# A change to a kernel

A Trainium2 kernel in raw Bass. Each change is traced through the code before it is run; then its result is given, and at the end why.

## The inputs

From the reference program:

~~~python
kernel_name = 'mk_flamingo_gated_d1_seqx_r2_4d1db9'
~~~

The reference program's inputs, by name, type and shape:

~~~text
x: float32 [8, 512, 512]
ctx_1024: float32 [8, 512, 512]
g_xattn: float32 [1]
g_ffn: float32 [1]
L0_xattn_Wq: float32 [512, 512]
L0_xattn_bq: float32 [512]
L0_xattn_Wk: float32 [512, 512]
L0_xattn_bk: float32 [512]
L0_xattn_Wv: float32 [512, 512]
L0_xattn_bv: float32 [512]
L0_xattn_Wo: float32 [512, 512]
L0_xattn_bo: float32 [512]
L0_ffn_Wr: float32 [512, 8]
L0_ffn_br: float32 [8]
L0_ffn_W1: float32 [8, 512, 2048]
L0_ffn_b1: float32 [8, 2048]
L0_ffn_W2: float32 [8, 2048, 512]
L0_ffn_b2: float32 [8, 512]
~~~

## The kernel

This version passes the check below. Parts that the changes do not touch are left out, as marked.

~~~python
import math
from contextlib import ExitStack
import concourse.bass as bass
from concourse import mybir
B, S, D = 8, 512, 512
H, HD = 16, 32
E, F = 8, 2048
N = B * S
CAP = math.ceil(1.2 * N / E)
P = 128
KT = D // P
NT = N // P
NG = H // 4
MT = F // P
C = 5
CP = CAP // C
assert C * CP == CAP and CP <= P
EPS = 1e-5
SX = 16.0
SW = 256.0
SQ = 16.0
SA = 64.0
f32, f16, bf16, i32 = mybir.dt.float32, mybir.dt.float16, mybir.dt.bfloat16, mybir.dt.int32
ALU = mybir.AluOpType
ACT = mybir.ActivationFunctionType
AX = mybir.AxisListType
VP = 5
# ... lines 28 to 49 left out
class Banks:
    def __init__(self):
        self.before, self.per, self.at = [0] * 8, [0] * 8, {}
# ... lines 53 to 55 left out
    def close(self, rounds):
        before, per, at = self.before, self.per, self.at
        self.before = [b + rounds * p for b, p in zip(before, per)]
# ... lines 59 to 63 left out
def layer_kernel(nc, x, ctx_in, g_x, g_f, Wq, bq, Wk, bk, Wv, bv, Wo, bo, Wr, br, W1, b1, W2, b2, out):
    x2_split = nc.dram_tensor("x2_split", (N, 2 * D), f16, kind="Internal").ap()
    qk_rows = nc.dram_tensor("qk_rows", (2, KT, 2, P, S), f16, kind="Internal").ap()
# ... lines 67 to 72 left out
    with stack:
        def sem(name):
            return stack.enter_context(nc.semaphore(name))
        def holder(es):
            return lambda name, shape, dt: es.enter_context(nc.sbuf_tensor(name, shape, dt))
        keep = holder(stack)
        ident = keep("ident", [P, P], f32)
        lg = keep("lg", [P, B + 1, KT * E], f32)
# ... lines 81 to 86 stand in the diff
        ones32 = sb("ones32", [P, 32], f32)
        wT = sb("wT", [P, 4, 2, KT, D], f16)
        bias_rows = sb("bias_rows", [12, P], f32)
# ... lines 90 to 123 left out
        w1 = sb("w1", [P, 2, KT, F], f16)
        w2 = sb("w2", [P, 2, MT, D], f16)
        stage = sb("stage", [P, 2, F], f32)
        xg = sb("xg", [CP, C, 2 * D], f16)
        xgT = sb("xgT", [P, 2, KT, CAP], f16)
# ... lines 129 to 134 left out
        ident16 = sb("ident16", [P, P], f16)
        hot = sb("hot", [P, NT, CP], bf16)
        iota_p = sb("iota_p", [P, CP], bf16)
        slot_p = sb("slot_p", [P, E, NT], f32)
        c_of = sb("c_of", [P, E, NT], f32)
        parts = sb("parts", [P, E, NT, VP], bf16)
# ... lines 141 to 144 left out
        by_tile = sb("by_tile", [P, CP], f32)
        select = sb("select", [P, 2 * C], f32)
        group = sb("group", [P, VW], f32)
        idx_new = sb("idx_new", [CP, C], i32)
        idx_now = sb("idx_now", [CP, C], i32)
        gate_new = sb("gate_new", [CP, C], f32)
# ... lines 151 to 176 stand in the diff
        banks = Banks()
        RING = (0, 1, 2, 4)
# ... lines 179 to 227 left out
        post = banks.close(1)
# ... lines 229 to 252 left out
        wr_zero, pick_ready = sem("wr_zero"), sem("pick_ready")
        k_ones = sem("k_ones")
        consts_ready, ident_zero = sem("consts_ready"), sem("ident_zero")
# ... lines 256 to 268 left out
        max_hi, max_split, mrow_ready = sem("max_hi"), sem("max_split"), sem("mrow_ready")
        mrow_in = [sem(f"mrow_in{g}") for g in range(NG)]
        pv_done = sem("pv_done")
        osum_ready, rinv_done, norm_done, a32_ready, a_hi, a_ready = (
            sem(n) for n in ("osum_ready", "rinv_done", "norm_done", "a32_ready", "a_hi", "a_ready"))
        xres_biased, x1_stored = sem("xres_biased"), sem("x1_stored")
# ... lines 275 to 285 stand in the diff
        xg_in, xgT_full, xgT_read = sem("xg_in"), sem("xgT_full"), sem("xgT_read")
        h_full, h_read, h_hi, h_ready = (sem(n) for n in ("h_full", "h_read", "h_hi", "h_ready"))
        y_full, b2_in, y_biased, y_ready, y_added = (sem(n) for n in ("y_full", "b2_in", "y_biased", "y_ready", "y_added"))
# ... lines 289 to 294 left out
        def stack_heads(eng, b, i):
# ... lines 296 to 300 left out
            for rows, part in enumerate(ROWS[n]):
                src = qk_rows[n, m, ("hi", "lo").index(part)].rearrange("(j d) s -> d j s", j=4)
                eng.dma_start(stk[32 * rows:32 * rows + 32, n, 4 * m:4 * m + 4, :], src).then_inc(stk_in[m], 16)
        def heads_stacked(eng, n):
            for i in range(NQ):
                eng.wait_ge(qk_out[i], 16 * n)
        def attention_over(eng):
# ... lines 308 to 313 stand in the diff
        @block.sync
        def _(sp):
            sp.dma_start(xin[:, :, :], x_b[0]).then_inc(x_in, 16)
# ... lines 317 to 344 left out
            def batch(b, first, last):
# ... lines 346 to 354 left out
                for g in range(NG):
                    sp.wait_ge(mrow_ready, NG * b + g + 1)
                    rows = stk[96:98, 0, 4 * g:4 * g + 4, :].rearrange("o h (t a q) -> o (h t) a q", t=KT, a=4)
# ... lines 358 to 375 left out
            sp.dma_start(b1_rows[:, :], b1.rearrange("e (m p) -> (e m) p", p=P)).then_inc(b1_in, 16)
            def chunk(n, i, src, parts):
                if not (isinstance(n, int) and n < 2):
                    sp.wait_ge(chunk_split, 4 * n - 4)
                dst = stage[:, i % 2, :].rearrange("p (k d) -> p k d", k=parts)
                sp.dma_start(dst, src.rearrange("(k p) d -> p k d", p=P)).then_inc(chunk_in[i % 2], 16)
# ... lines 382 to 388 stand in the diff
                    if i == 1:
                        sp.wait_ge(y_biased, C * e)
                        sp.dma_start(b2b[:, :], b2[bass.ds(e, 1), :].to_broadcast((CP, D))).then_inc(b2_in, 16)
                if not last:
                    w1_chunks(e + 1)
# ... lines 394 to 398 left out
        def _(pool):
            g = nc.gpsimd
            g.memset(ident[:, :], 0.0).then_inc(ident_zero, 1)
            g.memset(ones32[:, :], 1.0).then_inc(consts_ready, 1)
            g.memset(minus_half[:, :], -0.5).then_inc(consts_ready, 1)
            g.memset(x2n[:, :, :], 0.0).then_inc(consts_ready, 1)
            pool.wait_ge(ident_zero, 1)
            g.affine_select(out=ident[:, :], in_=ident[:, :], compare_op=ALU.not_equal, fill=1.0, base=0,
# ... lines 407 to 413 stand in the diff
                g.tensor_scalar(var_eps[:, which, tt:tt + 1], mv[:, which, tt, 1:2], EPS, 1.0 / SX ** 2,
                                ALU.add, ALU.mult).then_inc(ln_var[which], 1)
                pool.wait_ge(ln_var[which], n + 1)
                g.tensor_tensor(rstd[:, which, tt:tt + 1], var_eps[:, which, tt:tt + 1], minus_half[:, :],
# ... lines 418 to 423 stand in the diff
                    if i in (0, 2) and not first:
                        for tt in (i, i + 1):
# ... lines 426 to 447 left out
                for gr in range(NG):
# ... lines 449 to 454 left out
                    g.tensor_tensor(aT[:, 1, gr, :], a32[:, :], aT[:, 0, gr, :], ALU.subtract).then_inc(a_ready, 1)
            batch(0, True, False)
            with pool.Fori(1, B - 1) as b:
                batch(b, False, False)
            batch(B - 1, False, True)
            for tt in range(KT):
# ... lines 461 to 518 stand in the diff
                    gather(e + 1)
                for c in range(C):
# ... lines 521 to 533 left out
        def _(act):
# ... lines 535 to 555 left out
            def router_copy(where, b, slot):
                def rows():
                    for kt in range(KT):
                        ps, read = filled(act, where, ("x2T", kt), b)
                        s.activation(x2nT[:, kt, :], ps, ACT.Copy).then_inc(read, 1)
                def parts():
                    ps, read = filled(act, where, "lg_parts", b)
                    s.activation(lg_parts[:, :], ps, ACT.Copy).then_inc(read, 1)
                def logits():
                    ps, read = filled(act, where, "lg", b)
                    settle(act)
                    s.activation(lg[:, slot, :], ps[:, 0:KT * E], ACT.Copy).then_inc(read, 1)
                return rows, parts, logits
            def batch(b, last):
# ... lines 570 to 587 left out
                for t in range(SLOTS + 1):
# ... lines 589 to 600 left out
                    for hf in range(2):
                        if 0 <= u < UNITS:
# ... lines 603 to 605 left out
                            s.activation(pt[:, (2 * u + hf) % 4, :, :], psum[:, bank:bank + 2, :], ACT.Exp,
                                         scale=1.0 / (math.sqrt(HD) * SQ * SQ)).then_inc(read, 1)
# ... lines 608 to 615 left out
                    if t in GROUP_NORM:
                        gr = GROUP_NORM.index(t)
                        act.wait_ge(norm_done, NG * b + gr + 1)
                        s.activation(aT[:, 0, gr, :], t32[:, :], ACT.Identity, scale=SA,
                                     bias=bias[:, 8 + gr:9 + gr]).then_inc(a_hi, 1)
            batch(0, False)
# ... lines 622 to 646 stand in the diff
                    act.wait_ge(h_ready, MT * e + max(m - 3, 0))
                    for ch, (c0, c1) in enumerate(CHUNKS):
                        act.wait_ge(h_full, 2 * MT * e + 2 * m + ch + 1)
                        settle(act)
                        s.activation(h32[:, m % 4, c0:c1], psum[:, (2 * m + ch) % 4, 0:c1 - c0], ACT.Silu,
                                     scale=1.0 / (SX * SW), bias=b1c[:, e, m:m + 1]).then_inc(h_read, 1)
# ... lines 653 to 665 left out
        def _(dve):
# ... lines 667 to 670 left out
            def norm_stats(which, tt, n, src):
                v.bn_stats(stats[:, which, tt, :], src).then_inc(ln_stats[which], 1)
                dve.wait_ge(ln_stats[which], n + 1)
                settle(dve)
                v.bn_aggr(mv[:, which, tt, :], stats[:, which, tt, :]).then_inc(ln_mv[which], 1)
            def normalise(which, tt, n, src, dst, done):
# ... lines 677 to 682 stand in the diff
                    norm_stats(0, tt, tt, xin[:, tt, :])
                if tt > 0:
                    normalise(0, tt - 1, tt - 1, xin[:, tt - 1, :], xn[:, tt - 1, :], xn_ready)
            def inputs_split(b, n, kt):
                if not (isinstance(b, int) and b == 0):
# ... lines 688 to 704 left out
            def batch(b, last):
# ... lines 706 to 710 left out
                def reciprocals(g, quarters):
                    if g < NG - 1:
                        dve.wait_ge(osum_ready, (NG - 1) * b + g + 1)
                        sums = osum[:, g % 2, 1, :]
                    else:
                        dve.wait_ge(pv_done, UNITS * b + UNITS)
                        dve.wait_ge(norm_done, NG * b + g)
                        sums = psum[:, 7, :]
                    for i in quarters:
                        v.reciprocal(osum[:, g % 2, 1, i * P:(i + 1) * P], sums[:, i * P:(i + 1) * P]).then_inc(rinv_done, 1)
                for t in range(SLOTS + 1):
                    maxima(t, (0, 1))
                    if t % 4 == 0 and 4 <= t <= UNITS:
# ... lines 724 to 726 left out
                        best = mx[:, 16 * g:16 * g + 16]
# ... lines 728 to 763 left out
                for tt in range(KT):
# ... lines 765 to 767 left out
                    v.tensor_tensor(x2hl[:, tt, D:2 * D], x2n[:, tt, :], x2hl[:, tt, 0:D],
                                    ALU.subtract).then_inc(x2hl_ready, 1)
            batch(0, False)
            with dve.Fori(1, B - 1) as b:
                batch(b, False)
# ... lines 773 to 881 stand in the diff
                v.tensor_tensor(mask_e[:, :, :], c_of[:, n, :].rearrange("p (t o) -> p t o", o=1).to_broadcast((P, NT, C)),
                                c_row[:, :].rearrange("p (o c) -> p o c", o=1).to_broadcast((P, NT, C)),
                                ALU.is_equal).then_inc(val_ready, 1)
                dve.wait_ge(val_ready, 3 * n + 2)
                v.tensor_tensor(val_e[:, :, 0:VP * C].rearrange("p t (k c) -> p t k c", c=C),
                                mask_e[:, :, :].rearrange("p t (o c) -> p t o c", o=1).to_broadcast((P, NT, VP, C)),
                                parts[:, n, :, :].rearrange("p t (k o) -> p t k o", o=1).to_broadcast((P, NT, VP, C)),
                                ALU.mult).then_inc(val_ready, 1)
            def hot_rows(t):
                v.tensor_scalar(hot[:, t, :], iota_p[:, :], p_e[:, t:t + 1], None, ALU.is_equal).then_inc(hot_ready, 1)
            def copy_table(n):
                dve.wait_ge(tab_summed, n + 1)
                dve.wait_ge(tab_full, n)
                v.tensor_copy(by_tile[:, :], psum[:, 5, 0:CP]).then_inc(tab_copied, 1)
# ... lines 896 to 902 stand in the diff
                if q == 0:
                    dve.wait_ge(chunk_hi, n + 1)
# ... lines 905 to 921 stand in the diff
            def expert(e, more):
                for m in range(MT):
                    dve.wait_ge(h_hi, MT * e + m + 1)
                    v.tensor_tensor(hT[:, 1, m, :], h32[:, m % 4, :], hT[:, 0, m, :], ALU.subtract).then_inc(h_ready, 1)
# ... lines 926 to 964 left out
        def _(pe):
            t_ = nc.tensor
# ... lines 967 to 1002 left out
                def parts():
                    bank_of = [where(("x2T", kt), b)[0] for kt in range(KT)]
                    for kt in (kt for kt in range(KT) if bank_of[kt] not in bank_of[kt + 1:]):
                        copied(pe, where, ("x2T", kt), b)
                    dst, full = claim(pe, where, "lg_parts", b)
                    for kt in range(KT):
                        last = t_.matmul(dst[32 * kt:32 * kt + 32, :], wr[:, kt, :], x2nT[:, kt, :], start=True, stop=True)
                    last.then_inc(full, 1)
# ... lines 1011 to 1147 left out
            batch(B - 1, True)
            rows, parts, logits = router(post, 0, KT * B)
            rows()
            parts()
            logits()
# ... lines 1153 to 1170 stand in the diff
                    pe.wait_ge(y_biased, C * n - C)
                for t in range(NT):
# ... lines 1173 to 1175 left out
                    mm = t_.matmul(psum[32 * j:32 * j + 32, 5, 0:CP], val_e[:, t, :], hot[:, t, :],
                                   start=(t < 4), stop=(t >= NT - 4))
                mm.then_inc(tab_summed, 1)
            def select_slots(n):
                pe.wait_ge(tab_copied, n + 1)
# ... lines 1181 to 1189 stand in the diff
                last.then_inc(xgT_full, 1)
# ... lines 1191 to 1198 stand in the diff
                        pe.wait_ge(xgT_read, 8 * e + 8)
                    for ch in range(2):
# ... lines 1201 to 1218 left out
                for c in range(C):
# ... lines 1220 to 1226 left out
                    for k in range(MT):
# ... lines 1228 to 1233 left out
                        if not last and c >= 1 and k == MT // 2:
                            rows_in(e + 1, 2 * c - 2)
                            rows_in(e + 1, 2 * c - 1)
                    mm.then_inc(y_full, 1)
            expert(0, False)
            with pe.Fori(1, E - 1) as e:
                expert(e, False)
# ... lines 1241 to 1253 stand in the diff
def kernel(**inputs):
    import numpy as _np
# ... lines 1256 to 1268 left out
~~~

## The check

Each version is built for the chip and then run in the instruction-level simulator with its race detector on. The run must end, and the outputs must be finite and agree with the reference within bounds. A version can fail by a data race, a semaphore race, a deadlock, NaN or inf, wrong values, a read of memory that it has not written, or a refusal by the build. The simulator fills memory that was never written with NaN and refuses most reads of bytes that still belong to an earlier tile.

## Change 1, to the kernel above

~~~diff
--- before.py
+++ after.py
@@ -81,6 +81,11 @@
         brb = keep("brb", [P, E], f32)
         first8 = keep("first8", [P, E], f32)
         tgf = keep("tgf", [P, 2], f32)
+        col_no = keep("col_no", [P, 4], i32)
+        bits = keep("bits", [P, ROUNDS, 4], i32)
+        expert_of = keep("expert_of", [P, E], f32)
+        same_e = keep("same_e", [P, P], bf16)
+        rows_above = keep("rows_above", [P, P], bf16)
         psum = stack.enter_context(nc.psum_tensor("psum", [P, 8, 512], f32))
         att = ExitStack()
         sb = holder(att)
@@ -151,26 +156,26 @@
         gate_now = sb("gate_now", [CP, C], f32)
         routing = ExitStack()
         sr = holder(routing)
-        names = "prob hot1 score hot2 g cmp gt inc before pos".split()
-        r = {n: sr("r_" + n, [P, E * NT], f32) for n in names}
-        r.update({n: sr("r_" + n, [P, E * NT], bf16) for n in ("eq", "keep")})
-        rs = {n: sr("rs_" + n, [P, NT], f32) for n in "m1 z rz p1 s1 p2 s2".split()}
-        tri = sr("tri", [P, P], bf16)
-        ones = sr("ones", [P, P], bf16)
-        tok = sr("tok", [P, NT], f32)
+        names = "d prob hot1 score hot2 g gs".split()
+        r = {n: sr("r_" + n, [P, NT * E], f32) for n in names}
+        rs = {n: sr("rs_" + n, [P, NT], f32) for n in "m1 z rz s1 m2 s2".split()}
         tile_no = sr("tile_no", [P, NT], f32)
         row_no = sr("row_no", [P, NT], f32)
-        reset = sr("reset", [P, E * NT], f32)
-        tau = sr("tau", [P, E], i32)
-        cmp3 = sr("cmp3", [P, 3, E, NT], f32)
-        cand = sr("cand", [P, 3, E], i32)
-        bits_i = sr("bits_i", [P, 3, E], i32)
-        bit_f = sr("bit_f", [P, 3, E], f32)
-        reach = sr("reach", [P, 3, E], f32)
-        add_i = sr("add_i", [P, E], i32)
-        cnt3 = sr("cnt3", [P, 3 * E], bf16)
-        cnt = sr("cnt", [P, E], bf16)
-        room = sr("room", [P, E], f32)
+        reached = sr("reached", [P, 2 * P], bf16)
+        cand = sr("cand", [P, 2, 4], i32)
+        next_cand = sr("next_cand", [P, 4, 4], i32)
+        chosen = sr("chosen", [P, 4, 4], f32)
+        cnt = sr("cnt", [P, 4], bf16)
+        tau = sr("tau", [P, 1], f32)
+        totals = sr("totals", [P, 4], bf16)
+        first_kept = sr("first_kept", [P, 4], f32)
+        room = sr("room", [P, 1], f32)
+        marks = sr("marks", [P, 4, P + 1], f32)
+        running = sr("running", [P, 4, P + 1], f32)
+        restart = sr("restart", [P, 4, P + 1], f32)
+        kept_before = sr("kept_before", [P, 2, P + 1], f32)
+        kept = sr("kept", [P, 2, P], f32)
+        pos = sr("pos", [P, 2, P], f32)
         routing.close()
         hT = sb("hT", [P, 2, MT, CAP], f16)
         ffn.close()
@@ -275,11 +280,16 @@
         x2_hi, x2hl_ready, x2_stored = sem("x2_hi"), sem("x2hl_ready"), sem("x2_stored")
         b1_in = sem("b1_in")
         r_in, r_consts, r_step, r_tanh, r_exp = (sem(n) for n in ("r_in", "r_consts", "r_step", "r_tanh", "r_exp"))
-        r_sum, cnt_ready, cnt_summed, bit_step = (sem(n) for n in ("r_sum", "cnt_ready", "cnt_summed", "bit_step"))
+        bits_ready, masks_ready = sem("bits_ready"), sem("masks_ready")
+        gT_full, cnt_ready, cnt_summed, next_ready, round_step = (
+            sem(n) for n in ("gT_full", "cnt_ready", "cnt_summed", "next_ready", "round_step"))
+        marks_ready, rows_summed, kept_step, pos_full = (
+            sem(n) for n in ("marks_ready", "rows_summed", "kept_step", "pos_full"))
+        parts_ready, parts_left = sem("parts_ready"), sem("parts_left")
+        xg_first = [sem(f"xg_first{c}") for c in range(C)]
         chunk_in = [sem(f"chunk_in{i}") for i in range(2)]
-        chunk_hi, stage_scaled = sem("chunk_hi"), sem("stage_scaled")
+        chunk_hi = sem("chunk_hi")
         chunk_split = sem("chunk_split")
-        gate_step = sem("gate_step")
         val_ready, hot_ready, tab_summed, tab_copied = (sem(n) for n in ("val_ready", "hot_ready", "tab_summed", "tab_copied"))
         select_ready = sem("select_ready")
         tab_full, tab_read, idx_kept = sem("tab_full"), sem("tab_read"), sem("idx_kept")
@@ -308,6 +318,13 @@
             copied(eng, post, "lg")
             eng.wait_ge(x1_stored, 16 * KT * B)
             eng.wait_ge(x2_stored, 16 * KT * B)
+        def first_stage(i):
+            if i < 2:
+                return stage[:, i, :]
+            return w2[:, 1, 8 * (i - 2):8 * (i - 1), :].rearrange("p k d -> p (k d)").bitcast(f32)
+        def bank16_rows(k):
+            even = CP + CP % 2
+            return psum[:, k, :].bitcast(f16)[:, 0:2 * KT * even].rearrange("p (i q) -> p i q", q=even)[:, :, 0:CP]
         def bank16(k):
             even = CP + CP % 2
             return psum[:, k, :].bitcast(f16)[:, 0:C * even].rearrange("p (c q) -> p c q", q=even)[:, :, 0:CP]
@@ -382,7 +399,10 @@
             def w1_chunks(e):
                 for i in range(4):
                     chunk(8 * e + i, i, W1[e, i * P:(i + 1) * P, :], 1)
-            w1_chunks(0)
+            for i in range(4):
+                if i >= 2:
+                    sp.wait_ge(chunk_in[i % 2], 16)
+                sp.dma_start(first_stage(i), W1[0, i * P:(i + 1) * P, :]).then_inc(chunk_in[i % 2], 16)
             def expert(e, last):
                 for i in range(4):
                     chunk(8 * e + 4 + i, i, W2[e, i * 4 * P:(i + 1) * 4 * P, :], 4)
@@ -407,7 +427,8 @@
                             pattern=[[-1, P]], channel_multiplier=1).then_inc(consts_ready, 1)
             g.iota(first8[:, :], pattern=[[-1, E]], channel_multiplier=0, base=E,
                    allow_small_or_imprecise_dtypes=True).then_inc(consts_ready, 1)
-            pool.wait_ge(consts_ready, 5)
+            g.iota(col_no[:, :], pattern=[[1, 4]], channel_multiplier=0, base=0).then_inc(consts_ready, 1)
+            pool.wait_ge(consts_ready, 6)
             def inverse_deviation(which, tt, n):
                 pool.wait_ge(ln_mv[which], n + 1)
                 settle(pool)
@@ -418,6 +439,13 @@
                                 ALU.pow).then_inc(ln_rstd[which], 1)
             for tt in range(KT):
                 inverse_deviation(0, tt, tt)
+            pool.wait_ge(pick_ready, 2)
+            g.tensor_copy(same_e[:, :].rearrange("p (t e) -> p t e", e=E),
+                          expert_of[:, :].rearrange("p (o e) -> p o e", o=1).to_broadcast((P, NT // 2, E))).then_inc(masks_ready, 1)
+            pool.wait_ge(masks_ready, 1)
+            g.affine_select(out=rows_above[:, :].rearrange("p (t e) -> p t e", e=E),
+                            in_=same_e[:, :].rearrange("p (t e) -> p t e", e=E), compare_op=ALU.is_gt, fill=0.0, base=0,
+                            pattern=[[E, NT // 2], [0, E]], channel_multiplier=-1).then_inc(masks_ready, 1)
             def batch(b, first, last):
                 heads_stacked(pool, b)
                 for i, (which, m) in enumerate(QK_ORDER):
@@ -461,58 +489,34 @@
                 inverse_deviation(1, tt, KT * (B - 1) + tt)
             attention_over(pool)
             iota = dict(base=0, allow_small_or_imprecise_dtypes=True)
-            g.memset(tri[:, :], 1.0).then_inc(r_consts, 1)
-            g.memset(reset[:, :], 1.0).then_inc(r_consts, 1)
-            g.iota(tok[:, :], pattern=[[P, NT]], channel_multiplier=1, **iota).then_inc(r_consts, 1)
+            g.memset(restart[:, :, :], 1.0).then_inc(r_consts, 1)
             g.iota(c_row[:, :], pattern=[[1, C]], channel_multiplier=0, **iota).then_inc(r_consts, 1)
             g.iota(iota_p[:, :], pattern=[[1, CP]], channel_multiplier=0, **iota).then_inc(r_consts, 1)
-            g.memset(ones[:, :], 1.0).then_inc(r_consts, 1)
             g.iota(tile_no[:, :], pattern=[[1, NT]], channel_multiplier=0, **iota).then_inc(r_consts, 1)
             g.iota(row_no[:, :], pattern=[[0, NT]], channel_multiplier=1, **iota).then_inc(r_consts, 1)
-            g.memset(bit_f[:, :, :], float(1 << BITS - 2)).then_inc(r_consts, 1)
-            for k in range(3):
-                g.memset(bits_i[:, k, :], (k + 1) << BITS - 2).then_inc(r_consts, 1)
-                g.memset(cand[:, k, :], (k + 1) << BITS - 2).then_inc(r_consts, 1)
-            g.memset(tau[:, :], 0).then_inc(r_consts, 1)
+            g.memset(first_kept[:, 0:2], float(FAR)).then_inc(r_consts, 1)
+            g.memset(first_kept[:, 2:4], 0.0).then_inc(r_consts, 1)
+            g.memset(cnt[:, 0:1], float(2 * P)).then_inc(r_consts, 1)
             g.tensor_copy(ident16[:, :], ident[:, :]).then_inc(r_consts, 1)
-            pool.wait_ge(r_consts, 17)
+            pool.wait_ge(r_consts, 9)
             for k, numbers in enumerate((tile_no, row_no)):
                 g.tensor_copy(parts[:, :, :, k], numbers[:, :].rearrange("p (o t) -> p o t", o=1).to_broadcast(
                     (P, E, NT))).then_inc(r_consts, 1)
-            g.affine_select(out=tri[:, :], in_=tri[:, :], compare_op=ALU.is_gt, fill=0.0, base=0,
-                            pattern=[[1, P]], channel_multiplier=-1).then_inc(r_consts, 1)
-            g.memset(reset[:, :].rearrange("p (e t) -> p e t", e=E)[:, :, 0:1], 0.0).then_inc(r_consts, 1)
+            g.memset(restart[:, :, 0:1], 0.0).then_inc(r_consts, 1)
             g.memset(val_e[:, :, :], 0.0).then_inc(r_consts, 1)
+            for k in range(2, VP - 1):
+                pool.wait_ge(parts_ready, k)
+                gs = r["gs"][:, :].rearrange("p (t e) -> p e t", e=E)
+                g.tensor_tensor(gs, gs, parts[:, :, :, k], ALU.subtract).then_inc(parts_left, 1)
             def gather(n):
                 pool.wait_ge(tab_read, 2 * n + 2)
                 pool.wait_ge(xgT_full, 8 * n)
                 settle(pool)
                 for c in range(C):
+                    landed = xg_first[c] if isinstance(n, int) and n == 0 else xg_in
                     g.indirect_dma_start(
                         out=xg[:, c, :], out_offset=None, in_=x2_split[:, :],
-                        in_offset=bass.IndirectOffsetOnAxis(ap=idx_new[:, c:c + 1], axis=0)).then_inc(xg_in, 16)
-            for i in range(4):
-                pool.wait_ge(chunk_hi, i + 1)
-                pool.wait_ge(stage_scaled, i + 1)
-                for q in range(4):
-                    cols = slice(q * F // 4, (q + 1) * F // 4)
-                    g.tensor_tensor(w1[:, 1, i, cols], stage[:, i % 2, cols], w1[:, 0, i, cols],
-                                    ALU.subtract).then_inc(chunk_split, 1)
-            pool.wait_ge(r_step, R_KEEP)
-            pool.wait_ge(r_tanh, 1)
-            gate = r["g"][:, :].rearrange("p (e t) -> p e t", e=E)
-            gate_steps = [0]
-            def step(instruction):
-                instruction.then_inc(gate_step, 1)
-                gate_steps[0] += 1
-                pool.wait_ge(gate_step, gate_steps[0])
-            step(g.tensor_tensor(r["g"][:, :], r["g"][:, :], r["keep"][:, :], ALU.mult))
-            step(g.tensor_scalar(r["g"][:, :], r["g"][:, :], tgf[:, 1:2], None, ALU.mult))
-            for k in range(2, VP):
-                step(g.tensor_copy(parts[:, :, :, k], gate))
-                if k < VP - 1:
-                    step(g.tensor_tensor(gate, gate, parts[:, :, :, k], ALU.subtract))
-            assert gate_steps[0] == GATE_STEPS
+                        in_offset=bass.IndirectOffsetOnAxis(ap=idx_new[:, c:c + 1], axis=0)).then_inc(landed, 16)
             gather(0)
             def expert(e, last):
                 if not last:
@@ -622,25 +626,38 @@
             with act.Fori(1, B - 1) as b:
                 batch(b, False)
             batch(B - 1, True)
-            rows, parts, logits = router_copy(post, 0, B)
+            rows, sums, logits = router_copy(post, 0, B)
             rows()
-            parts()
+            sums()
             logits()
             attention_over(act)
             act.wait_ge(r_in, 32)
             s.activation(tgf[:, 1:2], tgf[:, 0:1], ACT.Tanh).then_inc(r_tanh, 1)
             act.wait_ge(r_step, R_LOGITS)
-            s.activation(r["prob"][:, :], r["prob"][:, :], ACT.Exp).then_inc(r_exp, 1)
+            s.activation(r["prob"][:, :], r["d"][:, :], ACT.Exp).then_inc(r_exp, 1)
             ps, read = filled(act, post, "b1")
             s.activation(b1c[:, :, :], ps[:, 0:P].rearrange("p (e m) -> p e m", e=E), ACT.Copy).then_inc(read, 1)
             def split_chunk(n, i, which):
                 act.wait_ge(chunk_in[i % 2], 8 * n + 16 - 8 * (i % 2))
                 dst = w1[:, 0, i, :] if which == 1 else w2[:, 0, 4 * i:4 * i + 4, :].rearrange("p k d -> p (k d)")
                 s.activation(dst, stage[:, i % 2, :], ACT.Copy, scale=SW).then_inc(chunk_hi, 1)
-            for i in range(4):
-                split_chunk(i, i, 1)
-                act.wait_ge(chunk_hi, i + 1)
-                s.activation(stage[:, i % 2, :], stage[:, i % 2, :], ACT.Copy, scale=SW).then_inc(stage_scaled, 1)
+            def first_hi(i):
+                act.wait_ge(chunk_in[i % 2], 16 * (i // 2) + 16)
+                s.activation(w1[:, 0, i, :], first_stage(i), ACT.Copy, scale=SW).then_inc(chunk_hi, 1)
+            first_hi(0)
+            first_hi(1)
+            act.wait_ge(r_step, R_GATES)
+            act.wait_ge(r_tanh, 1)
+            gs = r["gs"][:, :].rearrange("p (t e) -> p e t", e=E)
+            s.activation(r["gs"][:, :], r["g"][:, :], ACT.Copy, scale=tgf[:, 1:2]).then_inc(parts_ready, 1)
+            for k in range(2, VP):
+                if k == 2:
+                    act.wait_ge(parts_ready, 1)
+                else:
+                    act.wait_ge(parts_left, k - 2)
+                s.activation(parts[:, :, :, k], gs, ACT.Copy).then_inc(parts_ready, 1)
+            first_hi(2)
+            first_hi(3)
             copied(act, post, "b1")
             def expert(e, last):
                 for m in range(MT):
@@ -677,6 +694,10 @@
                 dve.wait_ge(ln_rstd[which], n + 1)
                 v.tensor_scalar(dst, src, mv[:, which, tt, 0:1], rstd[:, which, tt:tt + 1],
                                 ALU.subtract, ALU.mult).then_inc(done, 1)
+            v.reduce_sum(expert_of[:, :], ident[:, :].rearrange("p (t e) -> p e t", e=E), AX.X).then_inc(pick_ready, 1)
+            dve.wait_ge(consts_ready, 6)
+            for i in range(ROUNDS):
+                v.tensor_scalar(bits[:, i, :], col_no[:, :], BITS - 2 - 2 * i, None, ALU.logical_shift_left).then_inc(bits_ready, 1)
             dve.wait_ge(x_in, 16)
             for tt in range(KT + 1):
                 if tt < KT:
@@ -773,109 +794,111 @@
             batch(B - 1, True)
             attention_over(dve)
             dve.wait_ge(r_in, 32)
-            dve.wait_ge(consts_ready, 5)
-            steps = [0]
-            def step(instruction):
-                instruction.then_inc(r_step, 1)
-                steps[0] += 1
-                dve.wait_ge(r_step, steps[0])
+            dve.wait_ge(consts_ready, 6)
             def by_token(a):
                 return a.rearrange("p (t e) -> p t e", e=E)
             def by_expert(a):
-                return a.rearrange("p (e t) -> p e t", e=E)
+                return a.rearrange("p (t e) -> p e t", e=E)
             def over_e(a):
                 return a.rearrange("p (t o) -> p t o", o=1).to_broadcast((P, NT, E))
-            def over_t(a):
-                return a.rearrange("p (e o) -> p e o", o=1).to_broadcast((P, E, NT))
             def each_tile(a):
                 return a.rearrange("p (o e) -> p o e", o=1).to_broadcast((P, NT, E))
-            prob, hot1, score, hot2 = (by_token(r[n][:, :]) for n in ("prob", "hot1", "score", "hot2"))
+            d, prob, hot1, score, hot2, gate = (by_token(r[n][:, :]) for n in ("d", "prob", "hot1", "score", "hot2", "g"))
+            m1, z, rz, s1, m2, s2 = (rs[n][:, :] for n in ("m1", "z", "rz", "s1", "m2", "s2"))
             logits = lg[:, 1:, :].rearrange("p b (t e) -> p (b t) e", e=E)
-            step(v.scalar_tensor_tensor(prob, logits, 1.0 / SX, each_tile(brb[:, :]), ALU.mult, ALU.add))
-            step(v.reduce_max(rs["m1"][:, :], prob, AX.X))
-            step(v.tensor_tensor(prob, prob, over_e(rs["m1"][:, :]), ALU.subtract))
-            assert steps[0] == R_LOGITS
+            ranks = each_tile(first8[:, :])
+            v.scalar_tensor_tensor(d, logits, 1.0 / SX, each_tile(brb[:, :]), ALU.mult, ALU.add).then_inc(r_step, 1)
+            dve.wait_ge(r_step, 1)
+            v.reduce_max(m1, d, AX.X).then_inc(r_step, 1)
+            dve.wait_ge(r_step, 2)
+            v.tensor_tensor(d, d, over_e(m1), ALU.subtract).then_inc(r_step, 1)
             v.reduce_sum(group[:, :], ident[:, :].rearrange("p (j r) -> p r j", r=VW), AX.X).then_inc(select_ready, 1)
+            dve.wait_ge(r_step, 3)
+            v.scalar_tensor_tensor(score, d, 0.0, ranks, ALU.is_ge, ALU.mult).then_inc(r_step, 1)
             dve.wait_ge(select_ready, 1)
             v.scalar_tensor_tensor(select[:, 0:C], group[:, 0:C], float(P), group[:, C:2 * C], ALU.mult, ALU.add).then_inc(select_ready, 1)
+            dve.wait_ge(r_step, 4)
+            v.reduce_max(s1, score, AX.X).then_inc(r_step, 1)
             v.reduce_sum(select[:, C:2 * C], group[:, 2 * C:VP * C].rearrange("p (k c) -> p c k", c=C), AX.X).then_inc(select_ready, 1)
+            dve.wait_ge(r_step, 5)
+            v.tensor_tensor(hot1, score, over_e(s1), ALU.is_equal).then_inc(r_step, 1)
             dve.wait_ge(r_exp, 1)
-            step(v.reduce_sum(rs["z"][:, :], prob, AX.X))
-            step(v.reciprocal(rs["rz"][:, :], rs["z"][:, :]))
-            step(v.tensor_tensor(prob, prob, over_e(rs["rz"][:, :]), ALU.mult))
-            def highest(src, best, hot_out, first):
-                step(v.reduce_max(best, src, AX.X))
-                step(v.tensor_tensor(score, src, over_e(best), ALU.is_equal))
-                step(v.tensor_tensor(score, score, each_tile(first8[:, :]), ALU.mult))
-                step(v.reduce_max(first, score, AX.X))
-                step(v.tensor_tensor(hot_out, score, over_e(first), ALU.is_equal))
-            highest(prob, rs["p1"][:, :], hot1, rs["s1"][:, :])
-            step(v.scalar_tensor_tensor(score, hot1, -4.0, prob, ALU.mult, ALU.add))
-            step(v.tensor_copy(by_token(r["cmp"][:, :]), score))
-            highest(by_token(r["cmp"][:, :]), rs["p2"][:, :], hot2, rs["s2"][:, :])
-            step(v.tensor_tensor(hot1, hot1, hot2, ALU.add))
-            step(v.tensor_tensor(prob, prob, hot1, ALU.mult))
-            g_t = by_expert(r["g"][:, :]).rearrange("p e t -> p t e")
-            step(v.scalar_tensor_tensor(g_t, hot1, -1.0, prob, ALU.add, ALU.add))
-            gate, cmp = by_expert(r["g"][:, :]), by_expert(r["cmp"][:, :])
-            def find_bits(i, k):
-                def done(n):
-                    dve.wait_ge(bit_step, UNROLL * R_BIT * i + (R_BIT * k + n))
-                v.tensor_tensor(cmp3[:, :, :, :], r["g"][:, :].rearrange("p (o e t) -> p o e t", o=1, e=E).to_broadcast((P, 3, E, NT)),
-                                cand[:, :, :].bitcast(f32).rearrange("p k (e o) -> p k e o", o=1).to_broadcast((P, 3, E, NT)),
-                                ALU.is_ge).then_inc(bit_step, 1)
-                done(1)
-                with nc.allow_low_precision(reason="counts up to NT, exact in bfloat16"):
-                    v.reduce_sum(cnt3[:, :], cmp3[:, :, :, :].rearrange("p k e t -> p (k e) t"), AX.X).then_inc(cnt_ready, 1)
-                v.tensor_scalar(bits_i[:, :, :], bits_i[:, :, :], 2, None, ALU.logical_shift_right).then_inc(bit_step, 1)
-                dve.wait_ge(cnt_summed, UNROLL * i + (k + 1))
-                v.scalar_tensor_tensor(reach[:, :, :], psum[:, 1, 0:3 * E].rearrange("p (k e) -> p k e", e=E), CAP - 0.5,
-                                       bit_f[:, :, :], ALU.is_ge, ALU.mult).then_inc(bit_step, 1)
-                done(3)
-                with nc.allow_low_precision(reason="0 to 3 times a power of two, an exact int32"):
-                    v.reduce_sum(add_i[:, :], reach[:, :, :].rearrange("p k e -> p e k"), AX.X).then_inc(bit_step, 1)
-                v.tensor_scalar(bit_f[:, :, :], bit_f[:, :, :], 0.25, None, ALU.mult).then_inc(bit_step, 1)
-                done(5)
-                v.tensor_tensor(tau[:, :], tau[:, :], add_i[:, :], ALU.bitwise_or).then_inc(bit_step, 1)
-                done(6)
-                v.tensor_tensor(cand[:, :, :], tau[:, :].rearrange("p (o e) -> p o e", o=1).to_broadcast((P, 3, E)),
-                                bits_i[:, :, :], ALU.bitwise_or).then_inc(bit_step, 1)
-                done(7)
+            v.reduce_sum(z, prob, AX.X).then_inc(r_step, 1)
+            dve.wait_ge(r_step, 6)
+            v.scalar_tensor_tensor(d, hot1, -FLOOR, d, ALU.mult, ALU.add).then_inc(r_step, 1)
+            dve.wait_ge(r_step, 7)
+            v.reciprocal(rz, z).then_inc(r_step, 1)
+            dve.wait_ge(r_step, 8)
+            v.reduce_max(m2, d, AX.X).then_inc(r_step, 1)
+            dve.wait_ge(r_step, 9)
+            v.tensor_tensor(prob, prob, over_e(rz), ALU.mult).then_inc(r_step, 1)
+            dve.wait_ge(r_step, 10)
+            v.tensor_tensor(d, d, over_e(m2), ALU.subtract).then_inc(r_step, 1)
+            dve.wait_ge(r_step, 12)
+            v.scalar_tensor_tensor(score, d, 0.0, ranks, ALU.is_ge, ALU.mult).then_inc(r_step, 1)
+            dve.wait_ge(r_step, 13)
+            v.reduce_max(s2, score, AX.X).then_inc(r_step, 1)
+            dve.wait_ge(r_step, 14)
+            v.tensor_tensor(hot2, score, over_e(s2), ALU.is_equal).then_inc(r_step, 1)
+            dve.wait_ge(r_step, 15)
+            v.tensor_tensor(hot1, hot1, hot2, ALU.add).then_inc(r_step, 1)
+            dve.wait_ge(r_step, R_GATES - 1)
+            v.tensor_tensor(gate, prob, hot1, ALU.mult).then_inc(r_step, 1)
+            gates_T = psum[:, 2, 0:2 * P]
             dve.wait_ge(r_consts, R_CONSTS)
-            with dve.Fori(0, BITS // 2 // UNROLL) as i:
-                for k in range(UNROLL):
-                    find_bits(i, k)
-            eq, gt = by_expert(r["eq"][:, :]), by_expert(r["gt"][:, :])
-            tau_f = over_t(tau[:, :].bitcast(f32))
-            step(v.tensor_tensor(gt, gate, tau_f, ALU.is_gt))
-            step(v.tensor_tensor(eq, gate, tau_f, ALU.is_equal))
-            with nc.allow_low_precision(reason="counts up to NT, exact in bfloat16"):
-                v.reduce_sum(cnt[:, :], gt, AX.X).then_inc(cnt_ready, 1)
-            dve.wait_ge(cnt_summed, BITS // 2 + 1)
-            step(v.tensor_scalar(room[:, :], psum[:, 1, 0:E], -1.0, float(CAP), ALU.mult, ALU.add))
-            def count_before(n):
-                dve.wait_ge(r_sum, 2 * n + 2)
-                step(v.tensor_tensor_scan(r["inc"][:, :], reset[:, :], psum[:, 3, 0:E * NT], 0.0, ALU.mult, ALU.add))
-                step(v.tensor_tensor(r["before"][:, :], r["inc"][:, :], psum[:, 3, 0:E * NT], ALU.subtract))
-                step(v.tensor_tensor(r["before"][:, :], r["before"][:, :], psum[:, 2, 0:E * NT], ALU.add))
-            assert steps[0] == R_EQ
-            count_before(0)
-            before, keep_m = by_expert(r["before"][:, :]), by_expert(r["keep"][:, :])
-            step(v.tensor_tensor(keep_m, before, over_t(room[:, :]), ALU.is_lt))
-            step(v.tensor_tensor(keep_m, keep_m, eq, ALU.mult))
-            step(v.tensor_tensor(keep_m, keep_m, gt, ALU.add))
-            assert steps[0] == R_KEEP
-            count_before(1)
-            pos = by_expert(r["pos"][:, :])
-            kept = by_expert(r["inc"][:, :])[:, :, NT - 1:NT].to_broadcast((P, E, NT))
-            tok_e = tok[:, :].rearrange("p (o t) -> p o t", o=1).to_broadcast((P, E, NT))
-            step(v.tensor_tensor(pos, tok_e, kept, ALU.add))
-            step(v.scalar_tensor_tensor(pos, before, -2.0, pos, ALU.mult, ALU.add))
-            step(v.scalar_tensor_tensor(pos, keep_m, 0.0, pos, ALU.is_equal, ALU.mult))
-            step(v.tensor_tensor(pos, pos, before, ALU.add))
-            step(v.tensor_scalar(c_of[:, :, :], pos, (1.0 - CP) / 2, 1.0 / CP, ALU.add, ALU.mult))
-            step(v.tensor_scalar(c_of[:, :, :], c_of[:, :, :], WHOLE, WHOLE, ALU.add, ALU.subtract))
-            step(v.scalar_tensor_tensor(slot_p[:, :, :], c_of[:, :, :], -float(CP), pos, ALU.mult, ALU.add))
+            dve.wait_ge(bits_ready, ROUNDS)
+            dve.wait_ge(gT_full, 2)
+            for i in range(ROUNDS):
+                now = bits[:, 0, :] if i == 0 else cand[:, i % 2, :]
+                for j in range(1, 4):
+                    with nc.allow_low_precision(reason="counts up to 2 * P, exact in bfloat16"):
+                        v.tensor_scalar(reached[:, :], gates_T, now[:, j:j + 1].bitcast(f32), None, ALU.is_ge, ALU.add,
+                                        accum_out=cnt[:, j:j + 1]).then_inc(cnt_ready, 1)
+                if i < ROUNDS - 1:
+                    v.tensor_tensor(next_cand[:, :, :], now.rearrange("p (k o) -> p k o", o=1).to_broadcast((P, 4, 4)),
+                                    bits[:, i + 1, :].rearrange("p (o m) -> p o m", o=1).to_broadcast((P, 4, 4)),
+                                    ALU.bitwise_or).then_inc(next_ready, 1)
+                    dve.wait_ge(next_ready, i + 1)
+                    options, n = next_cand[:, :, :].bitcast(f32), 4
+                else:
+                    options, n = now.bitcast(f32).rearrange("p (k m) -> p k m", m=1), 1
+                dve.wait_ge(cnt_summed, i + 1)
+                v.scalar_tensor_tensor(chosen[:, :, 0:n], psum[:, 1, 0:4].rearrange("p (k o) -> p k o", o=1).to_broadcast((P, 4, n)),
+                                       CAP - 0.5, options, ALU.is_ge, ALU.mult).then_inc(round_step, 1)
+                dve.wait_ge(round_step, 2 * i + 1)
+                dst = cand[:, (i + 1) % 2, :].bitcast(f32) if i < ROUNDS - 1 else tau[:, :]
+                v.reduce_max(dst, chosen[:, :, 0:n].rearrange("p k m -> p m k"), AX.X).then_inc(round_step, 1)
+                dve.wait_ge(round_step, 2 * i + 2)
+            for kind, compare in enumerate((ALU.is_gt, ALU.is_equal)):
+                for half in range(2):
+                    j = 2 * kind + half
+                    with nc.allow_low_precision(reason="counts up to P, exact in bfloat16"):
+                        v.tensor_scalar(marks[:, j, 1:P + 1], gates_T[:, half * P:(half + 1) * P], tau[:, :], None, compare,
+                                        ALU.add, accum_out=totals[:, j:j + 1]).then_inc(marks_ready, 1)
+            dve.wait_ge(rows_summed, 1)
+            v.tensor_tensor(marks[:, :, 0:1], psum[:, 3, 0:4].rearrange("p (j o) -> p j o", o=1),
+                            first_kept[:, :].rearrange("p (j o) -> p j o", o=1), ALU.add).then_inc(kept_step, 1)
+            v.tensor_scalar(room[:, :], psum[:, 3, 4:5], -1.0, float(CAP), ALU.mult, ALU.add).then_inc(kept_step, 1)
+            dve.wait_ge(marks_ready, 4)
+            dve.wait_ge(kept_step, 2)
+            v.tensor_tensor_scan(running[:, :, :].rearrange("p j q -> p (j q)"), restart[:, :, :].rearrange("p j q -> p (j q)"),
+                                 marks[:, :, :].rearrange("p j q -> p (j q)"), 0.0, ALU.mult, ALU.add).then_inc(kept_step, 1)
+            dve.wait_ge(kept_step, 3)
+            v.scalar_tensor_tensor(kept_before[:, :, :], running[:, 2:4, :], room[:, :], running[:, 0:2, :],
+                                   ALU.min, ALU.add).then_inc(kept_step, 1)
+            dve.wait_ge(kept_step, 4)
+            v.tensor_tensor(kept[:, :, :], kept_before[:, :, 1:P + 1], kept_before[:, :, 0:P], ALU.subtract).then_inc(kept_step, 1)
+            dve.wait_ge(kept_step, 5)
+            v.scalar_tensor_tensor(pos[:, :, :], kept[:, :, :], -float(FAR), kept_before[:, :, 0:P],
+                                   ALU.mult, ALU.add).then_inc(kept_step, 1)
+            pos_e = by_expert(psum[:, 2, 0:NT * E])
+            dve.wait_ge(pos_full, 2)
+            v.tensor_scalar(c_of[:, :, :], pos_e, (1.0 - CP) / 2, 1.0 / CP, ALU.add, ALU.mult).then_inc(kept_step, 1)
+            dve.wait_ge(kept_step, 7)
+            v.tensor_scalar(c_of[:, :, :], c_of[:, :, :], WHOLE, WHOLE, ALU.add, ALU.subtract).then_inc(kept_step, 1)
+            dve.wait_ge(kept_step, 8)
+            v.scalar_tensor_tensor(slot_p[:, :, :], c_of[:, :, :], -float(CP), pos_e, ALU.mult, ALU.add).then_inc(kept_step, 1)
+            dve.wait_ge(kept_step, 9)
             def take_expert(n):
                 dve.wait_ge(tab_summed, n)
                 v.tensor_copy(p_e[:, :], slot_p[:, n, :]).then_inc(val_ready, 1)
@@ -896,7 +919,8 @@
             def read_table(n):
                 dve.wait_ge(tab_full, n + 1)
                 dve.wait_ge(idx_kept, 2 * n)
-                dve.wait_ge(xg_in, 16 * C * n)
+                if not (isinstance(n, int) and n < 2):
+                    dve.wait_ge(xg_in, 16 * C * n - 16 * C)
                 v.tensor_copy(idx_new[:, :], psum[0:CP, 5, 256:256 + C]).then_inc(tab_read, 1)
                 v.tensor_copy(gate_new[:, :], psum[0:CP, 5, 256 + C:256 + 2 * C]).then_inc(tab_read, 1)
             def split_quarter(n, i, q, which):
@@ -905,17 +929,31 @@
                 cols = slice(q * F // 4, (q + 1) * F // 4)
                 part = [w1[:, j, i, cols] if which == 1 else w2[:, j, 4 * i + q, :] for j in range(2)]
                 v.scalar_tensor_tensor(part[1], stage[:, i % 2, cols], SW, part[0], ALU.mult, ALU.subtract).then_inc(chunk_split, 1)
+            def first_lo(i, q):
+                if q == 0:
+                    dve.wait_ge(chunk_hi, i + 1)
+                cols = slice(q * F // 4, (q + 1) * F // 4)
+                v.scalar_tensor_tensor(w1[:, 1, i, cols], first_stage(i)[:, cols], SW, w1[:, 0, i, cols],
+                                       ALU.mult, ALU.subtract).then_inc(chunk_split, 1)
+            def copy_chunk(c):
+                dve.wait_ge(xgT_full, 8 if c == C - 1 else c + 1)
+                v.tensor_copy(xgT[:, :, :, c * CP:(c + 1) * CP].rearrange("p a k q -> p (a k) q"),
+                              bank16_rows(6 + c % 2)).then_inc(xgT_read, 4 if c == C - 1 else 1)
             def copy_rows(n, i):
                 dve.wait_ge(xgT_full, 8 * n + i + 1)
                 v.tensor_copy(xgT[:, i % 2, i // 2, :].rearrange("p (c q) -> p c q", q=CP), bank16(6 + i % 2)).then_inc(xgT_read, 1)
-            dve.wait_ge(gate_step, GATE_STEPS)
+            dve.wait_ge(parts_ready, VP - 1)
             take_expert(0)
             for t in range(NT):
                 hot_rows(t)
             copy_table(0)
             read_table(0)
-            for i in range(8):
-                copy_rows(0, i)
+            for i in range(4):
+                for q in range(4):
+                    first_lo(i, q)
+                    if i >= 2 and q % 2 == 1:
+                        copy_chunk(2 * (i - 2) + q // 2)
+            copy_chunk(C - 1)
             take_expert(1)
             for t in range(NT):
                 hot_rows(t)
@@ -1153,18 +1191,23 @@
             pe.wait_ge(b1_in, 16)
             dst, full = claim(pe, post, "b1")
             t_.transpose(dst[:, 0:P], b1_rows[:, :], ident[:, :]).then_inc(full, 1)
+            pe.wait_ge(r_step, R_GATES)
+            for half in range(2):
+                t_.transpose(psum[:, 2, half * P:(half + 1) * P], r["g"][:, half * P:(half + 1) * P], ident[:, :]).then_inc(gT_full, 1)
+            pe.wait_ge(masks_ready, 2)
             pe.wait_ge(r_consts, R_CONSTS)
-            def sum_counts(i, k, counts, n):
-                pe.wait_ge(cnt_ready, UNROLL * i + (k + 1))
-                t_.matmul(psum[:, 1, 0:n], ones[:, :], counts[:, :], start=True, stop=True).then_inc(cnt_summed, 1)
-            with pe.Fori(0, BITS // 2 // UNROLL) as i:
-                for k in range(UNROLL):
-                    sum_counts(i, k, cnt3, 3 * E)
-            sum_counts(BITS // 2 // UNROLL, 0, cnt, E)
-            for marks, n in (("eq", R_EQ), ("keep", R_KEEP)):
-                pe.wait_ge(r_step, n)
-                t_.matmul(psum[:, 2, 0:E * NT], tri[:, :], r[marks][:, :], start=True, stop=True).then_inc(r_sum, 1)
-                t_.matmul(psum[:, 3, 0:E * NT], ones[:, :], r[marks][:, :], start=True, stop=True).then_inc(r_sum, 1)
+            for i in range(ROUNDS):
+                pe.wait_ge(cnt_ready, 3 * i + 3)
+                t_.matmul(psum[:, 1, 0:4], same_e[:, :], cnt[:, :], start=True, stop=True).then_inc(cnt_summed, 1)
+            pe.wait_ge(marks_ready, 4)
+            t_.matmul(psum[:, 3, 0:4:2], rows_above[:, :], totals[:, 0:4:2], start=True, stop=True)
+            t_.matmul(psum[:, 3, 1:4:2], rows_above[:, :], totals[:, 1:4:2], start=True, stop=False)
+            t_.matmul(psum[:, 3, 1:4:2], same_e[:, :], totals[:, 0:4:2], start=False, stop=True)
+            t_.matmul(psum[:, 3, 4:5], same_e[:, :], totals[:, 0:1], start=True, stop=False)
+            t_.matmul(psum[:, 3, 4:5], same_e[:, :], totals[:, 1:2], start=False, stop=True).then_inc(rows_summed, 1)
+            pe.wait_ge(kept_step, 6)
+            for half in range(2):
+                t_.transpose(psum[:, 2, half * P:(half + 1) * P], pos[:, half, :], ident[:, :]).then_inc(pos_full, 1)
             def table(n):
                 pe.wait_ge(val_ready, 3 * n + 3)
                 if not (isinstance(n, int) and n == 0):
@@ -1181,9 +1224,8 @@
                 t_.matmul(psum[0:CP, 5, 256:256 + 2 * C], by_tile[:, :], select[:, :], start=True, stop=True).then_inc(tab_full, 1)
             def rows_in(n, i):
                 if i == 0:
-                    pe.wait_ge(xg_in, 16 * C * n + 16 * C)
-                if not (isinstance(n, int) and n == 0 and i < 2):
-                    pe.wait_ge(xgT_read, 8 * n + (i - 1))
+                    pe.wait_ge(xg_in, 16 * C * n)
+                pe.wait_ge(xgT_read, 8 * n + (i - 1))
                 for c in range(C):
                     col = (i % 2) * D + (i // 2) * P
                     last = t_.transpose(bank16(6 + i % 2)[:, c, :], xg[:, c, col:col + P], ident16[0:CP, 0:CP])
@@ -1191,8 +1233,13 @@
             table(0)
             pe.wait_ge(select_ready, 3)
             select_slots(0)
-            for i in range(8):
-                rows_in(0, i)
+            for c in range(C):
+                pe.wait_ge(xg_first[c], 16)
+                if c >= 2:
+                    pe.wait_ge(xgT_read, c - 1)
+                for i in range(2 * KT):
+                    last = t_.transpose(bank16_rows(6 + c % 2)[:, i, :], xg[:, c, i * P:(i + 1) * P], ident16[0:CP, 0:CP])
+                last.then_inc(xgT_full, 4 if c == C - 1 else 1)
             def expert(e, last):
                 for m in range(MT):
                     if m == 0:
@@ -1241,13 +1288,12 @@
             expert(E - 1, True)
 BITS = 30
 WHOLE = 1.5 * 2 ** 23
-UNROLL = 3
-R_BIT = 7
-GATE_STEPS = 7
-R_CONSTS = 22
+ROUNDS = BITS // 2
+FAR = 1024
+FLOOR = 3.0e38
+R_CONSTS = 13
 R_LOGITS = 3
-R_EQ = 24
-R_KEEP = R_EQ + 6
+R_GATES = 17
 _INS = ["x", "ctx_1024", "g_xattn", "g_ffn", "L0_xattn_Wq", "L0_xattn_bq", "L0_xattn_Wk", "L0_xattn_bk",
         "L0_xattn_Wv", "L0_xattn_bv", "L0_xattn_Wo", "L0_xattn_bo", "L0_ffn_Wr", "L0_ffn_br",
         "L0_ffn_W1", "L0_ffn_b1", "L0_ffn_W2", "L0_ffn_b2"]
~~~

### Trace

1. The diff, hunk by hunk.
 - Kept buffers: `col_no`, `bits`, `expert_of` [P, 8], `same_e`, `rows_above`.
 - Routing buffers: the old (e t) set becomes a (t e) set, with `marks`, `running`, `pos` and others.
 - Semaphores: `bits_ready`, `masks_ready`, `gT_full`, `next_ready`, `round_step`, `kept_step`, `pos_full`, `parts_ready`, `xg_first` and others come in; `r_sum`, `gate_step`, `bit_step`, `stage_scaled` go.
 - Helpers: `first_stage` (the spare half of `w2` as fp32), `bank16_rows`.
 - Sync: the first four W1 chunks land in `stage` and `w2`.
 - Pool: `col_no`, the two masks, new constants, gate residues; `gather(0)` uses one semaphore per chunk.
 - ScalarE: Exp from `d`, gate scaling and parts, `first_hi`.
 - VectorE: `expert_of`, `bits`, new top-2, new threshold search on transposed gates, slots, `first_lo`, `copy_chunk`.
 - TensorE: gate transposes into bank 2, counts in bank 1, sums in bank 3, chunk-wise row transposes.
 - Constants: ROUNDS 15, R_CONSTS 13, R_GATES 17.

2. Sizes. N = 4096, CAP = 615, CP = 123, NT = 32, E = 8, so NT*E = 256 = 2*P. The kept additions are 16 + 240 + 32 + 256 + 256 = 800 bytes per partition. The total cannot be formed, since most allocations are left out.

3. Pool constants. `consts_ready` gets ones32, minus_half, x2n, the `affine_select`, first8 and col_no: 6, as the waits now ask. `r_consts`: restart 1, c_row 2, iota_p 3, tile_no 4, row_no 5, first_kept 7, cnt 8, ident16 9; the wait is for 9. Two parts copies give 11, the restart column 12, `val_e` 13 = R_CONSTS. This closes.

4. The mask chain. What must `expert_of` hold? Pool reads it as `expert_of[:, :].rearrange("p (o e) -> p o e", o=1).to_broadcast((P, NT // 2, E))`, so it is 8 values per partition, a one at e = p mod 8. The writer is `v.reduce_sum(expert_of[:, :], ident[:, :].rearrange("p (t e) -> p t e", e=E), AX.X)`. The input view is [128, 16, 8], with e innermost.

5. Which axis does `AX.X` remove? The same kernel fixes it: `v.reduce_max(m1, d, AX.X)` takes `d` as [P, 32, 8] to `m1` [P, 32]; `v.reduce_sum(group[:, :], ident[:, :].rearrange("p (j r) -> p r j", r=VW), AX.X)` puts the summed j last and leaves VW columns; `reduce_max(dst, chosen... "p k m -> p m k")` puts k last. So `AX.X` removes the innermost dim.

6. Applied to `expert_of`: reducing e leaves [128, 16], one per t, while the destination is [128, 8]. To sum over t the view would have to place t last, as `by_expert` does with "p (t e) -> p e t". Sixteen results per partition meet eight places. This is no harmless transposition such as a square shape would allow. The Trainium skill's DVE state page says a program that writes more or fewer elements than its destination pattern promises hangs the engine, so the operand pair is illegal for the hardware; a shape test in the builder is the natural place for it to fall.

7. Could a different reading save it? If only the first eight results were stored, `expert_of[p, j]` would be 1 where j = p // 8, not p mod 8, and zero for p above 63. Then `same_e` would sum the wrong rows and values would be wrong. So no reading makes this line right.

8. Ordering of the same line. `ident` is made by Pool, and the printed `dve.wait_ge(consts_ready, 6)` comes after this reduce. Whether an earlier wait covers it lies in lines 667 to 670, left out. Likewise the other increment of `pick_ready` is left out. No finding is drawn.

9. Top-2 counts on `r_step`: d 1, m1 2, subtract 3, score 4, s1 5, hot1 6, z 7, d 8, rz 9, m2 10, prob 11, d 12, score 13, s2 14, hot2 15, hot1 16, gate 17. The waits 8, 9, 10, 12 to 16 each cover the producer. The rewrite of `d` at 8 follows `r_exp`, so ScalarE's read is over. Closed.

10. Search rounds. Three counts per round give `cnt_ready` 3, 24 at i = 7, and 45 at i = 14; PE waits for 3*i + 3. `cnt_summed` returns i + 1. The next counts come after `round_step` 2*i + 2, so PE has finished reading `cnt`. Column 0 holds 256, exact in bf16. Closed apart from the mask.

11. Bank 3 sums: `0:4:2` finishes in one matmul; `1:4:2` starts and is continued with no other start between; column 4 likewise. The PSUM page's bit clearing therefore hits no open group. `kept_step` reaches 6 at `pos`, PE waits for 6 and overwrites bank 2 after the DVE waited on `marks_ready` 4. Closed.

12. `rows_above` keeps 8*t - p > 0 among equal experts, which is strictly earlier tiles: correct given a right `same_e`.

13. Parts: ScalarE increments `parts_ready` to 1 for the scaling and to 2, 3, 4 for k = 2, 3, 4; Pool subtracts after 2 and 3, and ScalarE waits for `parts_left` 1 and 2. DVE waits for VP - 1 = 4. Closed.

14. First rows: `xgT_full` goes 1, 2, 3, 4, 8 and `xgT_read` the same; chunk c waits for c - 1, the read of chunk c - 2 in that bank. `read_table(1)` rewrites `idx_new` without an `xg_in` wait, but DVE has passed `xgT_full` 8, which PE reached after all five `xg_first` waits. Closed.

15. `first_stage(2)` uses 8*512 f16 = 8192 bytes = 2048 fp32, the chunk size. The two chunks fill the low half's 16 rows exactly. Closed.

16. Weighing. The one certain fault is the `expert_of` reduction, whose 16 results do not fit an output of 8. It is met while the instruction is built, before any schedule matters. Ordering on `ident` is unresolved and would come later. The forecast is that the build refuses the kernel on that shape; wrong values or a hang would follow only if it were let through.

Verdict before the run: the build refuses it (chance of passing: 4 in 100).

### Result

The version failed with a data race.

~~~text
RaceCondition: Single-core race (core 0)
WRITE(reached) without proper synchronization with prior op WRITE(reached) which is DVE instruction #1204, but this WRITE is only synchronized with DVE instructions through #1203.
Prior Instruction I-3878 : DVE TensorScalarPtr wait:S[gT_full]>=2 out=[dt.bfloat16@reached_set:[[256, 128], [1, 256]], dt.bfloat16@cnt_set+1:[[4, 128], [1, 1]]] in=[dt.float32@psum_set+1024:[[4096, 128], [1, 256]], dt.float32@bits_set+1:[[60, 128], [1, 1]]] op0=AluOpType.is_ge reverse0=False op1=AluOpType.add reverse1=False apply_transpose=False is_tensor_scalar_addr=False is_scalar_tensor_tensor=False is_tensor_tensor_scan=False negate_second_output=False  update:S[cnt_ready]++1
Current Instruction I-3879 : DVE TensorScalarPtr out=[dt.bfloat16@reached_set:[[256, 128], [1, 256]], dt.bfloat16@cnt_set+2:[[4, 128], [1, 1]]] in=[dt.float32@psum_set+1024:[[4096, 128], [1, 256]], dt.float32@bits_set+2:[[60, 128], [1, 1]]] op0=AluOpType.is_ge reverse0=False op1=AluOpType.add reverse1=False apply_transpose=False is_tensor_scalar_addr=False is_scalar_tensor_tensor=False is_tensor_tensor_scan=False negate_second_output=False  update:S[cnt_ready]++1
~~~

## Why change 1 failed

Another version passed the same check. Against the failing version:

~~~diff
--- before.py
+++ after.py
@@ -161,7 +161,7 @@
         rs = {n: sr("rs_" + n, [P, NT], f32) for n in "m1 z rz s1 m2 s2".split()}
         tile_no = sr("tile_no", [P, NT], f32)
         row_no = sr("row_no", [P, NT], f32)
-        reached = sr("reached", [P, 2 * P], bf16)
+        reached = sr("reached", [P, 3, 2 * P], bf16)
         cand = sr("cand", [P, 2, 4], i32)
         next_cand = sr("next_cand", [P, 4, 4], i32)
         chosen = sr("chosen", [P, 4, 4], f32)
@@ -852,7 +852,7 @@
                 now = bits[:, 0, :] if i == 0 else cand[:, i % 2, :]
                 for j in range(1, 4):
                     with nc.allow_low_precision(reason="counts up to 2 * P, exact in bfloat16"):
-                        v.tensor_scalar(reached[:, :], gates_T, now[:, j:j + 1].bitcast(f32), None, ALU.is_ge, ALU.add,
+                        v.tensor_scalar(reached[:, j - 1, :], gates_T, now[:, j:j + 1].bitcast(f32), None, ALU.is_ge, ALU.add,
                                         accum_out=cnt[:, j:j + 1]).then_inc(cnt_ready, 1)
                 if i < ROUNDS - 1:
                     v.tensor_tensor(next_cand[:, :, :], now.rearrange("p (k o) -> p k o", o=1).to_broadcast((P, 4, 4)),
~~~

The message names two consecutive writes, I-3878 and I-3879. They are the j = 1 and j = 2 trips of `for j in range(1, 4)`: `cnt_set+1` then `cnt_set+2`, both with `out` covering all 256 columns of `reached`. Each ends in `.then_inc(cnt_ready, 1)`, but VectorE never waits on `cnt_ready` between trips, so the second is synchronized only through #1203 while the first is #1204. The rule comes from the message: two VectorE writes of the same bytes need a wait or an explicit drain between them; queue order does not count.

Both repair hunks bear on it. `[P, 3, 2 * P]` and `reached[:, j - 1, :]` give each trip its own 512 bytes per partition, 1,536 in all. Reuse in the next round is ordered: TensorE waits for `cnt_ready` at 3*i + 3, and VectorE then waits for `cnt_summed` at i + 1.

No printed line reads `reached`; only the `accum_out` columns of `cnt` are used. They are disjoint, and TensorE reads them after all three increments. Whichever write of the scratch lands last therefore changes no result: checker only, settled by the code, with no chip run. The repair removes the reported overlap, but no value was at stake.

The trace in hindsight. Step 10 went wrong. It checked `cnt` and the semaphore totals and ended "Closed apart from the mask", never asking where the main output of `v.tensor_scalar(reached[:, :], ...)` goes. The printed loop has three writes to one tile with no `dve.wait_ge` between them, while the four `marks` writes go to separate `marks[:, j, 1:P + 1]`.

Steps 4, 6 and 7 are false about the `expert_of` reduction; step 5 is right that `AX.X` removes the innermost dim. The `expert_of` line is unchanged in the version that passed, so it neither breaks the build nor gives wrong masks. The view needed is "p (t e) -> p e t", whose innermost t is summed to eight values, with the one at p mod 8; step 4's quotation with "p t e" is a misquotation. Step 16 rested on it, and so did step 10's remark about the mask. The passing version has no such second fault.

To carry over. When an instruction with `accum_out` is repeated in a loop, check its discarded main output too: under this race detector, back-to-back VectorE writes to one scratch tile need a wait or an explicit drain between them, or separate slots, even if nothing reads it.
